# A change to a kernel

A Trainium2 kernel in raw Bass. Each change is traced through the code before it is run; then its result is given, and at the end why.

## The inputs

From the reference program:

~~~python
kernel_name = 'mk_adj_ffn_d1_adj_r2_e1c5f3'
_drawn_inputs = setup_inputs
def setup_inputs(seed: int=0):
    np.random.seed(seed)
    _w = jnp.asarray
    def _rec_inputs():
        import jax
        import jax.numpy as jnp
        _gk = jax.random.key(seed)
        x = -0.0002928 + 1 * jax.random.normal(jax.random.fold_in(_gk, 1), (4096, 256), jnp.float32)
        _w = (1.0 + jnp.arange(4096, dtype=jnp.float32)) ** (-0.5)
        _w = _w / _w.mean()
        _pij = jnp.clip(0.000976562 * _w[:, None] * _w[None, :], 0.0, 1.0)
        _a = jax.random.uniform(jax.random.fold_in(_gk, 2), (4096, 4096)) < _pij
        _a = jnp.logical_or(_a, jnp.eye(4096, dtype=bool))
        _af = _a.astype(jnp.float32)
        _af = _af * jax.random.uniform(jax.random.fold_in(_gk, 3), (4096, 4096), jnp.float32, 0.05, 1)
        adj = _af
        return (x, adj)
    x, adj = _rec_inputs()
    def _L0_gnn_setup():
        import jax, jax.numpy as jnp
        import numpy as np
        N = 4096
        IN_C = 256
        OUT_C = 256
        key = jax.random.key(seed)
        k1, k2, k3 = jax.random.split(key, 3)
        x = jax.random.normal(k1, (N, IN_C), dtype=jnp.float32)
        adj = jax.random.uniform(k2, (N, N), dtype=jnp.float32)
        w = jax.random.uniform(k3, (IN_C, OUT_C), dtype=jnp.float32)
        return {'x': x, 'adj': adj, 'w': w}
    _L0_gnn_all = _L0_gnn_setup()
    _L0_gnn_in = {k: v for k, v in _L0_gnn_all.items() if k in ('w',)}
    del _L0_gnn_all
    def _L0_ffn_setup():
        import jax, jax.numpy as jnp
        import numpy as np
        B, S, H, E, K = (8, 2048, 256, 8, 2)
        key = jax.random.key(seed)
        ks = jax.random.split(key, 7)
        s_h = 1.0 / np.sqrt(H)
        s_2h = 1.0 / np.sqrt(2 * H)
        return {'x': jax.random.normal(ks[0], (B, S, H), dtype=jnp.float32), 'gate_w': jax.random.uniform(ks[1], (H, E), minval=-s_h, maxval=s_h, dtype=jnp.float32), 'gate_b': jax.random.uniform(ks[2], (E,), minval=-s_h, maxval=s_h, dtype=jnp.float32), 'w1': jax.random.uniform(ks[3], (E, H, 2 * H), minval=-s_h, maxval=s_h, dtype=jnp.float32), 'b1': jax.random.uniform(ks[4], (E, 2 * H), minval=-s_h, maxval=s_h, dtype=jnp.float32), 'w2': jax.random.uniform(ks[5], (E, 2 * H, H), minval=-s_2h, maxval=s_2h, dtype=jnp.float32), 'b2': jax.random.uniform(ks[6], (E, H), minval=-s_2h, maxval=s_2h, dtype=jnp.float32)}
    _L0_ffn_all = _L0_ffn_setup()
    _L0_ffn_in = {k: v for k, v in _L0_ffn_all.items() if k in ('gate_w', 'gate_b', 'w1', 'b1', 'w2', 'b2')}
    del _L0_ffn_all
    return {'x': x, 'adj': adj, 'L0_gnn_w': _L0_gnn_in['w'], 'L0_ffn_gate_w': _L0_ffn_in['gate_w'], 'L0_ffn_gate_b': _L0_ffn_in['gate_b'], 'L0_ffn_w1': _L0_ffn_in['w1'], 'L0_ffn_b1': _L0_ffn_in['b1'], 'L0_ffn_w2': _L0_ffn_in['w2'], 'L0_ffn_b2': _L0_ffn_in['b2']}
def setup_inputs(seed=0):
    import zlib
    import numpy as np
    out = dict(_drawn_inputs(seed))
    spreads = {}
    factors = {'L0_ffn_gate_b': 3.717, 'L0_ffn_b1': 8.0, 'L0_ffn_b2': 7.128}
    for name, (base, spread) in spreads.items():
        noise = np.random.default_rng([zlib.crc32(name.encode()), seed]).standard_normal(out[name].shape)
        drawn = base * np.exp(spread * noise) if base else spread * noise
        out[name] = jnp.asarray(drawn.astype(out[name].dtype))
    for name, factor in factors.items():
        out[name] = (out[name] * factor).astype(out[name].dtype)
    return out
~~~

## The kernel

This version passes the check below. Parts that the changes do not touch are left out, as marked.

~~~python
from contextlib import ExitStack
import concourse.bass as bass
from concourse import mybir
F32 = mybir.dt.float32
F32R = mybir.dt.float32r
BF16 = mybir.dt.bfloat16
I32 = mybir.dt.int32
U32 = mybir.dt.uint32
ALU = mybir.AluOpType
ACT = mybir.ActivationFunctionType
AX = mybir.AxisListType
P = 128
N = 4096
C = 256
KC = C // P
NT = N // P
BW = 512
SUB = BW // P
NB = N // BW
NPAIR = NB // 2
PT = 2 * SUB
RING = 4
EARLY = 6
SUM_LAG = 3
YT = 2
NY = NT // YT
EPS = 1e-5
DEG, BOTH, PROD = "deg", "both", "prod"
def plan():
    deg = [[(DEG, jp, t, s) for jp in range(t, NPAIR) for s in range(4)] for t in range(NPAIR)] + [[]]
    steps = []
    left = deg[0] + deg[1][:4]
    for t in range(NPAIR):
        both = [(BOTH, jp, t, s) for jp in range(t) for s in range(4)]
        before = left + both if t < 2 else spread(both[:-4], left) + both[-4:]
        ahead = deg[t + 1][4:] if t == 0 else deg[t + 1]
        now = len(ahead) if t == NPAIR - 2 else len(ahead) // 2
        after = spread([(PROD, t, ip, s) for ip in range(t + 1) for s in range(4)], ahead[:now])
        left = ahead[now:]
        steps.append((before, after))
    return steps
def spread(pieces, others):
    out, k = [], 0
    for n, piece in enumerate(pieces):
        out.append(piece)
        while k < len(others) and (k + 1) * len(pieces) <= (n + 1) * len(others):
            out.append(others[k])
            k += 1
    return out
E = 8
F = 512
KF = F // P
SLOTS = 2 * NT + E - 1
PAD_ROW = 2 * N
FAR = 3.0e38
CW = 2 * NT
WIDTHS = dict(ident=P, before=P, lane=P, tile=SLOTS, expert=E, step=NT, column=CW, row=1)
def const_slices():
    at, out = 0, {}
    for name, width in WIDTHS.items():
        out[name] = slice(at, at + width)
        at += width
    return out, at
class Chain:
    def __init__(self, eng, sem):
        self.eng, self.sem, self.base, self.n = eng, sem, 0, 0
    def step(self, ins):
        self.n += 1
        ins.then_inc(self.sem, 1)
        self.eng.wait_ge(self.sem, self.base + self.n)
class Block:
    def __init__(self, n, kind, t, jp, ip, s, n_deg, n_both, n_prod):
        self.n, self.kind, self.t, self.jp, self.ip, self.s = n, kind, t, jp, ip, s
        self.j, self.strip, self.i = 2 * jp + s % 2, s // 2, 2 * ip + s // 2
        self.slot, self.load = n % RING, n // RING + 1
        self.multiplies = kind != DEG
        self.n_deg, self.n_both, self.n_prod = n_deg, n_both, n_prod
        self.halved = kind == DEG and ip < 2
def blocks_of(steps):
    out, n, n_deg, n_both, n_prod = [], 0, 0, 0, 0
    for t, parts in enumerate(steps):
        both = []
        for part in parts:
            row = []
            for kind, jp, ip, s in part:
                row.append(Block(n, kind, t, jp, ip, s, n_deg, n_both, n_prod))
                n += 1
                n_deg += kind == DEG
                n_both += kind == BOTH
                n_prod += kind != DEG
            both.append(row)
        out.append(both)
    return out
def graph_layer(nc, ctx, x, adj, adj_rows, w, gate_w, gate_b, const, rows, consts, at_const, acc, lg,
                weights):
    steps = blocks_of(plan())
    every = [b for step in steps for part in step for b in part]
    at = {b.n: b for b in every}
    last_t = NPAIR - 1
    def sb(name, shape, dt=F32):
        return ctx.enter_context(nc.sbuf_tensor(name, shape, dt))
    def ps(name, shape):
        return ctx.enter_context(nc.psum_tensor(name, shape, F32))
    def sem(name):
        return ctx.enter_context(nc.semaphore(name))
# ... lines 106 to 108 left out
    z = sb("z", [P, PT, C])
    raw = sb("raw", [P, RING, SUB, BW])
    parts_a = w2l.rearrange("p e k c -> p (e k c)").rearrange("p (h n a i) -> p h n a i", h=2, n=2, a=SUB)
    ar, al = parts_a[:, 0], parts_a[:, 1]
    sum_a = sb("sum_a", [P, NT, NPAIR])
    sum_v = sb("sum_v", [P, 2, 2, BW])
    sum_p = sb("sum_p", [P, 2, 2, BW])
    w_raw = sb("w_raw", [P, KC, C])
    wr = sb("wr", [P, KC, C], F32R)
# ... lines 118 to 131 left out
    ee_end = ee + xe
    tail_slot = every[-4].slot
    x_end = raw[:, tail_slot, :, :]
    early = [raw[:, (tail_slot + 1 + n // 2) % RING, 2 * (n % 2):2 * (n % 2) + 2, :].rearrange("p a i -> p (a i)")
             for n in range(EARLY)]
    xh = [sum_v[:, k // 2, k % 2, :] for k in range(4)]
    xht = [sum_p[:, k // 2, k % 2, :] for k in range(4)]
    ps_prod = ps("ps_prod", [P, 2, SUB, C])
    ps_x = ps("ps_x", [P, 2, BW])
# ... lines 141 to 145 left out
    ident = consts[:, at_const["ident"]]
    x_loaded = [sem(f"x_loaded{i}") for i in range(NPAIR)]
    raw_loaded = [sem(f"raw_loaded{i}") for i in range(RING)]
    ones_set = sem("ones_set")
    w_high = sem("w_high")
# ... lines 151 to 162 left out
    summed_a = sem("summed_a")
    halved = sem("halved")
    summed_v = sem("summed_v")
    summed_p = sem("summed_p")
    folded_p = sem("folded_p")
    folded = sem("folded")
    deg_made = sem("deg_made")
    deg_inv = sem("deg_inv")
# ... lines 171 to 197 left out
    BP = PT // YT
    adj_rows_v = adj_rows.rearrange("(b r p) (jp j) -> b jp p r j", r=2, p=P, jp=NPAIR)
    def rows_added(b):
        return [p.n_prod for p in every if p.kind == PROD and p.t == last_t][0] // 2 + b * YT // SUB + 1
    def n_both(t):
        return sum(b.kind == BOTH for b in every if b.t <= t)
    def n_sums(t):
        return max(b.n_deg + 1 for b in every if b.kind == DEG and b.ip == t)
    block = ctx.enter_context(nc.Block())
    @block.sync
    def _(sp):
        def load_x(t):
            sp.dma_start(acc[:, t * PT:(t + 1) * PT, :], x_pair[t]).then_inc(x_loaded[t], 16)
        def store_rows(pair):
            for q in range(BP):
                b = pair * BP + q
                sp.wait_ge(xh_ready, b + 1)
                sp.dma_start(rows_v[b], xh[q].rearrange("p (t c) -> p t c", t=YT)).then_inc(rows_stored[q], 16)
        load_x(0)
        sp.dma_start(w_raw[:, :, :], w.rearrange("(k p) c -> p k c", p=P)).then_inc(w_loaded, 16)
        sp.dma_start(consts[:, :], const).then_inc(const_loaded, 16)
        for b in every:
            if b.n >= RING:
                old = at[b.n - RING]
                if old.kind == DEG:
                    sp.wait_ge(summed_a, old.n_deg + 1)
                if old.kind == BOTH:
                    sp.wait_ge(summed_v, old.n_both + 1)
                    sp.wait_ge(summed_p, old.n_both + 1)
                if old.multiplies:
                    sp.wait_ge(a_low, old.n_prod + 1)
            if b.kind == DEG:
                sp.dma_start(raw[:, b.slot, :, :].rearrange("p (r a) j -> p r (a j)", r=2),
                             adj_rows_v[b.ip * SUB + b.s, b.jp]).then_inc(raw_loaded[b.slot], 16)
            else:
                sp.dma_start(raw[:, b.slot, :, :], adj[b.j, b.i]).then_inc(raw_loaded[b.slot], 16)
            if b.n in (0, 1, 2):
                load_x(b.n + 1)
            if b.n == RING:
                sp.dma_start(gw[:, :, :], gate_w.rearrange("(k p) e -> p k e", p=P)).then_inc(gate_loaded, 16)
                sp.dma_start(gb[:, 0, :], gate_b.partition_broadcast(P)).then_inc(gate_loaded, 16)
            if b.kind == PROD and b.t == last_t and b.ip >= 2 and b.s == 3:
                store_rows(b.ip - 2)
        sp.wait_ge(a_low, every[-4].n_prod + 1)
        sp.dma_start(x_end.rearrange("p a i -> p (a i)").rearrange("p (t c) -> p t c", c=C), x_pair[last_t]
                     ).then_inc(x_end_loaded, 16)
        store_rows(NPAIR - 2)
        sp.wait_ge(block_done, every[-1].n_prod + 1)
        for n in range(EARLY):
            weights.load(sp, n, early[n])
        store_rows(NPAIR - 1)
        for q in range(4):
            sp.wait_ge(rows_stored[q], 16 * NPAIR)
    @block.gpsimd
    def _(pool):
        pool.memset(ones[:, :], 1.0).then_inc(ones_set, 1)
        for b in every:
            if b.halved:
                pool.wait_ge(raw_loaded[b.slot], 16 * b.load)
                halves = raw[:, b.slot, :, :].rearrange("p (r a) j -> p r a j", r=2)
                pool.tensor_tensor(halves[:, :, 0, :], halves[:, :, 0, :], halves[:, :, 1, :], ALU.add
                                   ).then_inc(halved, 1)
        for t in range(1, NPAIR):
            for b in steps[t][0]:
                if b.kind != BOTH:
                    continue
                pool.wait_ge(raw_loaded[b.slot], 16 * b.load)
                out = sum_p[:, b.strip, :, :]
                src = raw[:, b.slot, 2:4, :]
                if b.n_both:
                    pool.wait_ge(summed_p, b.n_both)
                if b.jp == 0 and b.s % 2 == 0:
                    if b.t > 1:
                        pool.wait_ge(folded, b.t - 1)
                    pool.tensor_copy(out, src).then_inc(summed_p, 1)
                else:
                    pool.tensor_tensor(out, out, src, ALU.add).then_inc(summed_p, 1)
            pool.wait_ge(summed_p, n_both(t))
            pool.tensor_tensor(sum_p[:, :, 0, :], sum_p[:, :, 0, :], sum_p[:, :, 1, :], ALU.add
                               ).then_inc(folded_p, 1)
        def load(b):
            if b >= 2:
                pool.wait_ge(relu_added, b - 1)
            pool.dma_start(xe[b % 2].rearrange("p (t c) -> p t c", t=YT), x_v[b]).then_inc(xe_loaded[b % 2], 16)
        pool.wait_ge(z_added, NPAIR)
        load(0)
        load(1)
        for b in range(NY - BP):
            pool.wait_ge(xe_loaded[b % 2], 16 * (b // 2 + 1))
            pool.wait_ge(e_ready, b + 1)
            for n in range(b * YT, (b + 1) * YT):
                last = pool.tensor_scalar(acc[:, n, :], acc[:, n, :], 0.0, dinv[:, n:n + 1], ALU.max, ALU.mult)
            last.then_inc(relu_made, 1)
            pool.wait_ge(relu_made, b + 1)
            a = acc[:, b * YT:(b + 1) * YT, :].rearrange(flat)
            pool.tensor_tensor(a, a, xe[b % 2], ALU.add).then_inc(relu_added, 1)
            if b + 2 < NY - BP:
                load(b + 2)
        for n in range(EARLY):
            weights.low_part(pool, n, early[n])
    @block.scalar
    def _(act):
        def xt_high_part(b):
            act.wait_ge(xt_made, b + 1)
            if b >= 2:
                act.wait_ge(y_made, b - 1)
            act.activation(xtr[:, b % 2, :], ps_x[:, b % 2, :], ACT.Copy).then_inc(xt_high, 1)
        def y_high_part(b):
            act.wait_ge(y_made, b + 1)
            act.activation(zr[:, b * YT:(b + 1) * YT, :].rearrange(flat), ps_y[:, b % 2, :],
                           ACT.Copy).then_inc(y_high, 1)
        def a_high_part(b):
            act.wait_ge(raw_loaded[b.slot], 16 * b.load)
            if b.n_prod >= 2:
                act.wait_ge(block_done, b.n_prod - 1)
            act.activation(ar[:, b.n_prod % 2, :, :], raw[:, b.slot, :, :], ACT.Copy).then_inc(a_high, 1)
        def sum_rows(b):
            if b.halved:
                act.wait_ge(halved, b.n_deg + 1)
            else:
                act.wait_ge(raw_loaded[b.slot], 16 * b.load)
            for k in range(2):
                tile = b.ip * PT + b.s * 2 + k
                half = raw[:, b.slot, 2 * k:2 * k + (1 if b.halved else 2), :]
                last = act.activation(half, half, ACT.Copy, accum_out=sum_a[:, tile, b.jp:b.jp + 1])
            last.then_inc(summed_a, 1)
        def degree_root(t):
            act.wait_ge(deg_inv, t + 1)
            act.activation(rs[:, 1, :], rs[:, 0, :], ACT.Sqrt).then_inc(deg_root, 1)
        def z_high_part(t):
            act.wait_ge(dinv_ready, t + 1)
            for i in range(PT):
                n = t * PT + i
                last = act.activation(zr[:, n, :], z[:, i, :], ACT.Copy, scale=dinv[:, n:n + 1])
                if i % SUB == SUB - 1:
                    last.then_inc(z_high, 1)
        def exps(b):
            act.wait_ge(acc_added, rows_added(b))
            e, used = (ee[b % 2], b - 1) if b < NY - BP else (ee_end[b % BP], NY - BP)
            if b >= 2:
                act.wait_ge(x2_ready, used)
            for i in range(YT):
                n = b * YT + i
                last = act.activation(e[:, i * C:(i + 1) * C], acc[:, n, :], ACT.Exp, scale=dinv[:, n:n + 1])
            last.then_inc(e_ready, 1)
        def row_root(pair, inv, root):
            act.wait_ge(inv, pair + 1)
            act.activation(rs[:, 1, :], rs[:, 0, :], ACT.Sqrt).then_inc(root, 1)
        def turned_rows(pair, batches):
            for q in batches:
                b = pair * BP + q
                act.wait_ge(xh_turned, b + 1)
                if pair:
                    act.wait_ge(logits_made, b - BP + 1)
                act.activation(xht[q], ps_x[:, q % 2, :], ACT.Copy).then_inc(xht_ready, 1)
        act.wait_ge(w_loaded, 16)
        act.activation(wr[:, :, :], w_raw[:, :, :], ACT.Copy).then_inc(w_high, 1)
        first = list(steps[0][0])
        row_root(0, var_inv, var_root)
        for b in range(1, NY + 2):
            if b % BP == 3 and b // BP + 1 < NPAIR:
                row_root(b // BP + 1, var_inv, var_root)
            if b <= NY:
                xt_high_part(b - 1)
            if b >= 2:
                y_high_part(b - 2)
            if b >= SUM_LAG and first[0].ip == 0:
                sum_rows(first.pop(0))
        while first[0].ip == 0:
            sum_rows(first.pop(0))
        for t, (before, after) in enumerate(steps):
            rest = before if t else first
            if t == 0:
                degree_root(t)
            for n, b in enumerate(rest):
                if t == 0 and n == 1:
                    z_high_part(t)
                if b.kind == DEG:
                    sum_rows(b)
                else:
                    a_high_part(b)
            if t:
                degree_root(t)
                z_high_part(t)
            for b in after:
                if b.kind == DEG:
                    sum_rows(b)
                    continue
                pair = b.ip - 1
                last_rows = t == last_t and b.ip
                if last_rows and b.s == 0:
                    exps(pair * BP)
                    exps(pair * BP + 1)
                if last_rows and b.s == 2:
                    exps(pair * BP + 2)
                    exps(pair * BP + 3)
                if t == last_t and b.ip >= 2 and b.s >= 2:
                    turned_rows(b.ip - 2, (0, 1) if b.s == 2 else (2, 3))
                a_high_part(b)
                if last_rows and b.s == 3:
                    row_root(pair, var2_inv, var2_root)
        turned_rows(last_t - 1, range(BP))
        for q in range(BP):
            exps(last_t * BP + q)
        for n in range(EARLY):
            weights.high_part(act, n, early[n])
        row_root(last_t, var2_inv, var2_root)
        turned_rows(last_t, range(BP))
    @block.vector
    def _(dve):
        chain = Chain(dve, v_step)
        step = chain.step
        def newton(out, a, r, tmp, ready=None):
            step(dve.tensor_tensor(tmp, r, r, ALU.mult))
            step(dve.tensor_tensor(tmp, tmp, a, ALU.mult))
            step(dve.tensor_scalar(tmp, tmp, -0.5, 1.5, ALU.mult, ALU.add))
            last = dve.tensor_tensor(out, r, tmp, ALU.mult)
            if ready:
                last.then_inc(ready, 1)
            else:
                step(last)
        def statistics(t, tiles):
            for i in tiles:
                last = dve.bn_stats(stats[:, i, :], acc[:, t * PT + i, :])
            return last
        def variances(t, inv):
            for i in range(PT):
                last = dve.bn_aggr(mv[:, t * PT + i, :], stats[:, i, :])
            step(last)
            step(dve.tensor_scalar(rs[:, 2, :], mv[:, t * PT:(t + 1) * PT, 1], EPS, None, ALU.add))
            dve.reciprocal(rs[:, 0, :], rs[:, 2, :]).then_inc(inv, 1)
        def deviations(t, root):
            dve.wait_ge(root, t + 1)
            newton(rstd[:, t * PT:(t + 1) * PT], rs[:, 2, :], rs[:, 1, :], rs[:, 0, :], rstd_ready)
        def normalise(b):
            dve.wait_ge(rstd_ready, b // BP + 1)
            for i in range(b * YT, (b + 1) * YT):
                last = dve.tensor_scalar(acc[:, i, :], acc[:, i, :], mv[:, i, 0:1], rstd[:, i:i + 1],
                                         ALU.subtract, ALU.mult)
            last.then_inc(xn_ready, 1)
        def xt_low_part(b):
            dve.wait_ge(xt_high, b + 1)
            dve.tensor_tensor(xtl[:, b % 2, :], ps_x[:, b % 2, :], xtr[:, b % 2, :].bitcast(F32),
                              ALU.subtract).then_inc(xt_low, 1)
        def y_low_part(b):
            dve.wait_ge(y_high, b + 1)
            rows_ = slice(b * YT, (b + 1) * YT)
            dve.tensor_tensor(zl[:, rows_, :].rearrange(flat), ps_y[:, b % 2, :],
                              zr[:, rows_, :].rearrange(flat).bitcast(F32), ALU.subtract).then_inc(y_low, 1)
        def sum_block(b):
            dve.wait_ge(raw_loaded[b.slot], 16 * b.load)
            out = sum_v[:, b.strip, :, :]
            src = raw[:, b.slot, 0:2, :]
            if b.n_both:
                dve.wait_ge(summed_v, b.n_both)
            if b.jp == 0 and b.s % 2 == 0:
                if b.t > 1:
                    dve.wait_ge(deg_made, b.t - 1)
                dve.tensor_copy(out, src).then_inc(summed_v, 1)
            else:
                dve.tensor_tensor(out, out, src, ALU.add).then_inc(summed_v, 1)
        def fold(t):
            dve.wait_ge(summed_v, n_both(t))
            step(dve.tensor_tensor(sum_v[:, :, 0, :], sum_v[:, :, 0, :], sum_v[:, :, 1, :], ALU.add))
            dve.wait_ge(folded_p, t)
            dve.tensor_tensor(sum_v[:, :, 0, :], sum_v[:, :, 0, :], sum_p[:, :, 0, :], ALU.add).then_inc(folded, 1)
        pending = []
        strips = [0]
        def add_strip():
            b = pending.pop(0)
            dve.wait_ge(block_done, b.n_prod + 1)
            if strips[0]:
                dve.wait_ge(acc_added, strips[0])
            strips[0] += 1
            out = acc[:, b.i * SUB:(b.i + 1) * SUB, :]
            if b.kind == BOTH and b.jp == 0:
                dve.tensor_copy(out, ps_prod[:, b.strip, :, :]).then_inc(acc_added, 1)
            else:
                dve.tensor_tensor(out, ps_prod[:, b.strip, :, :], out, ALU.add).then_inc(acc_added, 1)
        def a_low_part(b):
            dve.wait_ge(a_high, b.n_prod + 1)
            k = b.n_prod % 2
            dve.tensor_tensor(al[:, k, :, :], raw[:, b.slot, :, :], ar[:, k, :, :].bitcast(F32),
                              ALU.subtract).then_inc(a_low, 1)
            if pending and pending[0].n_prod + 2 <= b.n_prod:
                add_strip()
            if b.s % 2 == 1:
                pending.append(b)
        def z_whole(t):
            pair = slice(t * PT, (t + 1) * PT)
            if t:
                dve.wait_ge(z_added, t)
            step(dve.tensor_tensor(z[:, :, :], zr[:, pair, :].bitcast(F32), zl[:, pair, :].bitcast(F32), ALU.add))
        def degrees(t):
            dve.wait_ge(summed_a, n_sums(t))
            step(dve.tensor_reduce(rs[:, 2, :], sum_a[:, t * PT:(t + 1) * PT, t:], AX.X, ALU.add))
            step(dve.tensor_scalar(rs[:, 2, :], rs[:, 2, :], 1.0, None, ALU.add))
            if t:
                dve.wait_ge(deg_made, t)
                step(dve.tensor_tensor(rs[:, 2, :], rs[:, 2, :], ps_x[:, 0, 0:PT], ALU.add))
            dve.reciprocal(rs[:, 0, :], rs[:, 2, :]).then_inc(deg_inv, 1)
            dve.wait_ge(deg_root, t + 1)
            newton(dinv[:, t * PT:(t + 1) * PT], rs[:, 2, :], rs[:, 1, :], rs[:, 0, :], dinv_ready)
        def z_low_part(t):
            for half in range(2):
                dve.wait_ge(z_high, 2 * t + half + 1)
                for i in range(half * SUB, (half + 1) * SUB):
                    n = t * PT + i
                    last = dve.scalar_tensor_tensor(zl[:, n, :], z[:, i, :], dinv[:, n:n + 1],
                                                    zr[:, n, :].bitcast(F32), ALU.mult, ALU.subtract)
                last.then_inc(z_low, 1)
        def add_z(t):
            if strips[0]:
                dve.wait_ge(acc_added, strips[0])
            for i in range(PT):
                n = t * PT + i
                if t:
                    last = dve.scalar_tensor_tensor(acc[:, n, :], z[:, i, :], dinv[:, n:n + 1], acc[:, n, :],
                                                    ALU.mult, ALU.add)
                else:
                    last = dve.tensor_scalar(acc[:, n, :], z[:, i, :], dinv[:, n:n + 1], None, ALU.mult)
            last.then_inc(z_added, 1)
            dve.wait_ge(z_added, t + 1)
        def x2(b):
            a = acc[:, b * YT:(b + 1) * YT, :].rearrange(flat)
            e = ee[b % 2]
            if b < NY - BP:
                dve.wait_ge(relu_added, b + 1)
            else:
                dve.wait_ge(relu_end, b - (NY - BP) + 1)
                e = ee_end[b % BP]
            dve.scalar_tensor_tensor(a, e, 1.0, a, ALU.min, ALU.add).then_inc(x2_ready, 1)
        def relu_x(b):
            a = acc[:, b * YT:(b + 1) * YT, :].rearrange(flat)
            dve.wait_ge(e_ready, b + 1)
            for n in range(b * YT, (b + 1) * YT):
                last = dve.tensor_scalar(acc[:, n, :], acc[:, n, :], 0.0, dinv[:, n:n + 1], ALU.max, ALU.mult)
            step(last)
            dve.tensor_tensor(a, a, x_end[:, b % BP, :], ALU.add).then_inc(relu_end, 1)
        def normalise_rows(pair):
            for q in range(BP):
                b = pair * BP + q
                if pair:
                    dve.wait_ge(rows_stored[q], 16 * pair)
                    dve.wait_ge(xh_turned, b - BP + 1)
                for i in range(YT):
                    n = b * YT + i
                    last = dve.tensor_scalar(xh[q][:, i * C:(i + 1) * C], acc[:, n, :], mv[:, n, 0:1],
                                             rstd[:, n:n + 1], ALU.subtract, ALU.mult)
                last.then_inc(xh_ready, 1)
        def deviations2(pair):
            step(statistics(pair, range(PT)))
            variances(pair, var2_inv)
            deviations(pair, var2_root)
            dve.wait_ge(rstd_ready, NPAIR + pair + 1)
        dve.wait_ge(w_high, 1)
        dve.tensor_tensor(wl[:, :, :], w_raw[:, :, :], wr[:, :, :].bitcast(F32), ALU.subtract).then_inc(w_low, 1)
# ... lines 555 to 559 left out
        def prepare(b):
            pair, phase = b // BP + 1, b % BP
            if pair == NPAIR or b >= NY:
                return
            if phase == 0:
# ... lines 565 to 573 left out
        for b in range(1, NY + 2):
# ... lines 575 to 580 left out
            prepare(b)
        for t, (before, after) in enumerate(steps):
            z_whole(t)
            if t:
                both = [b for b in before if b.multiplies]
                for b in both[:-2]:
                    sum_block(b)
                    a_low_part(b)
                sum_block(both[-2])
                sum_block(both[-1])
                fold(t)
                for b in both[-2:]:
                    a_low_part(b)
            degrees(t)
            z_low_part(t)
            for b in after:
                if b.kind == DEG:
                    continue
                pair = b.ip - 1
                a_low_part(b)
                if b.ip == 0 and b.s == 1:
                    add_z(t)
                if t == last_t and b.ip:
                    if b.s == 0:
                        x2(pair * BP)
# ... lines 606 to 611 left out
                    if b.s == 3:
                        deviations2(pair)
                        normalise_rows(pair)
        while pending:
            add_strip()
        dve.wait_ge(x_end_loaded, 16)
# ... lines 618 to 629 left out
    def _(pe):
        def transposes(b):
            pe.wait_ge(xn_ready, b + 1)
            if b >= 2:
                pe.wait_ge(xt_low, b - 1)
            for i in range(YT):
                for k in range(KC):
                    at_ = (i * KC + k) * P
                    last = pe.transpose(ps_x[:, b % 2, at_:at_ + P], acc[:, b * YT + i, k * P:(k + 1) * P], ident)
            last.then_inc(xt_made, 1)
        def y_tiles(b):
# ... lines 641 to 643 left out
            for i in range(YT):
                for k in range(KC):
                    at_ = (i * KC + k) * P
                    hi, lo = (v[:, b % 2, at_:at_ + P] for v in (xtr, xtl))
                    for q, (lhs, rhs) in enumerate(((hi, wr), (hi, wl), (lo, wr))):
                        last = pe.matmul(ps_y[:, b % 2, i * C:(i + 1) * C], lhs, rhs[:, k, :],
                                         start=(i == 0 and k == 0 and q == 0), stop=(k == KC - 1 and q == 2),
                                         skip_group_check=True)
            last.then_inc(y_made, 1)
        def product_group(first, added, j_tile, between=None):
            for s in range(4):
                strip, half = s // 2, s % 2
                pe.wait_ge(a_low, first + (s + 1))
                if half == 0 and added is not None:
                    pe.wait_ge(acc_added, added + strip)
                for i in range(SUB):
                    for sub in range(SUB):
# ... lines 661 to 671 left out
        def degrees(t):
            pe.wait_ge(folded, t)
            for i in range(PT):
                part = sum_v[:, i // SUB, 0, i % SUB * P:(i % SUB + 1) * P]
                last = pe.matmul(ps_x[:, 0, i:i + 1], part, ones[:, :], start=True, stop=True)
            last.then_inc(deg_made, 1)
        def turn_rows(first, batches):
            for q in batches:
                pe.wait_ge(xh_ready, first + (q + 1))
                if q >= 2:
                    pe.wait_ge(xht_ready, first + (q - 1))
                for m in range(YT * KC):
                    last = pe.transpose(ps_x[:, q % 2, m * P:(m + 1) * P], xh[q][:, m * P:(m + 1) * P], ident)
                last.then_inc(xh_turned, 1)
        def row_logits(first, batches):
            for q in batches:
                pe.wait_ge(xht_ready, first + (q + 1))
                for i in range(YT):
                    out = ps_y[:, 0, bass.ds((first + q) * (YT * E) + i * E, E)]
                    for k in range(KC):
                        m = i * KC + k
                        last = pe.matmul(out, xht[q][:, m * P:(m + 1) * P], gw[:, k, :],
                                         start=(k == 0), stop=(k == KC - 1), skip_group_check=True)
                last.then_inc(logits_made, 1)
        def logits_step(first, s):
            if s:
                row_logits(first, (2 * s - 2, 2 * s - 1))
            if s < 2:
                turn_rows(first, (2 * s, 2 * s + 1))
# ... lines 701 to 709 left out
        for t, (before, after) in enumerate(steps):
# ... lines 711 to 720 left out
            product_group(base, base // 2 - 1 if t else None, t * PT,
                          lambda s: pe.wait_ge(z_low, 2 * t + 2) if s == 0 else None)
            if 0 < t < last_t:
                with pe.Fori(0, t) as g:
# ... lines 725 to 734 left out
class Weights:
    COUNT = 2 * E
    def __init__(self, nc, ctx, w1, w2):
        self.nc, self.ctx, self.w1, self.w2 = nc, ctx, w1, w2
        self.w1r, self.w1l = self.tensor("w1r", KC, F), self.tensor("w1l", KC, F)
        self.w2r, self.w2l = None, self.tensor("w2l", KF, C)
        self.loaded = [ctx.enter_context(nc.semaphore(f"weights_loaded{n}")) for n in range(self.COUNT)]
        self.high_ready = ctx.enter_context(nc.semaphore("weights_high_ready"))
        self.low_ready = ctx.enter_context(nc.semaphore("weights_low_ready"))
    def tensor(self, name, chunks, width):
        return self.ctx.enter_context(self.nc.sbuf_tensor(name, [P, E, chunks, width], F32R))
    def parts(self, n):
        high, low = (self.w1r, self.w1l) if n < E else (self.w2r, self.w2l)
        return high[:, n % E].rearrange("p k f -> p (k f)"), low[:, n % E].rearrange("p k f -> p (k f)")
    def load(self, sp, n, buffer):
        src = self.w1[n] if n < E else self.w2[n - E]
        sp.dma_start(buffer.rearrange("p (k f) -> p k f", f=src.shape[1]), src.rearrange("(k p) f -> p k f", p=P)
                     ).then_inc(self.loaded[n], 16)
    def high_part(self, act, n, buffer):
        act.wait_ge(self.loaded[n], 16)
        act.activation(self.parts(n)[0], buffer, ACT.Copy).then_inc(self.high_ready, 1)
    def low_part(self, pool, n, buffer):
        high, low = self.parts(n)
        pool.wait_ge(self.high_ready, n + 1)
        pool.tensor_tensor(low, buffer, high.bitcast(F32), ALU.subtract).then_inc(self.low_ready, 1)
def route(nc, ctx, weights, b1, consts, at, lg, wts, ids, dst, tile_expert, b1a, b1_loaded):
    def sb(name, shape, dt=F32):
        return ctx.enter_context(nc.sbuf_tensor(name, shape, dt))
    def ps(name, shape):
        return ctx.enter_context(nc.psum_tensor(name, shape, F32))
    def sem(name):
        return ctx.enter_context(nc.semaphore(name))
    STAGES = 4
    stage = [b1a[:, 2 * k:2 * k + 2, :].rearrange("p e f -> p (e f)") for k in range(STAGES)]
    GROUP = 8
# ... lines 770 to 807 left out
    def K(name):
        return consts[:, at[name]]
    block = ctx.enter_context(nc.Block())
    @block.gpsimd
    def _(pool):
        pool.memset(ones[:, :], 1.0).then_inc(ones2_set, 1)
        pool.memset(keep[:, :, :], 1.0).then_inc(ones2_set, 1)
        pool.wait_ge(ones2_set, 2)
        pool.memset(keep[:, :, 0:1], 0.0).then_inc(ones2_set, 1)
        for n in range(EARLY, Weights.COUNT):
            weights.low_part(pool, n, stage[n % STAGES])
    @block.sync
    def _(sp):
        for n in range(EARLY, Weights.COUNT):
            if n >= EARLY + STAGES:
                sp.wait_ge(weights.low_ready, n - STAGES + 1)
            weights.load(sp, n, stage[n % STAGES])
        sp.wait_ge(weights.low_ready, Weights.COUNT)
        sp.dma_start(b1a[:, :, :], b1.rearrange("e f -> (e f)").partition_broadcast(P)).then_inc(b1_loaded, 16)
    @block.scalar
    def _(act):
        act.wait_ge(diff_ready, 1)
        act.activation(col[:, 3, :], col[:, 2, :], ACT.Exp).then_inc(exp_ready, 1)
        matrices = list(range(EARLY, Weights.COUNT))
        for g in range(CW // GROUP):
            for n in matrices[:2 if g < 2 else 1]:
                weights.high_part(act, matrices.pop(0), stage[n % STAGES])
            act.wait_ge(equal_ready, g + 1)
            if g >= 2:
                act.wait_ge(hot_used, g - 1)
            act.activation(hot_q[:, g % 2, :, 1, :], equal[:, g % 2], ACT.Copy, scale=K("row")
                           ).then_inc(row_ready, 1)
        for n in matrices:
            weights.high_part(act, n, stage[n % STAGES])
    @block.vector
    def _(dve):
        ch = Chain(dve, v_chain)
        step = ch.step
        def over_e(ap):
            return ap.unsqueeze(2).broadcast_to([P, NT, E])
        def over_t(ap):
            return ap.unsqueeze(1).broadcast_to([P, NT, E])
# ... lines 850 to 852 left out
        idx = over_t(K("expert"))
        def pick(src, top, hot):
            step(dve.tensor_reduce(top, src, AX.X, ALU.max))
            step(dve.tensor_tensor(cand[:, :, :], src, over_e(top), ALU.is_equal))
            step(dve.scalar_tensor_tensor(cand[:, :, :], cand[:, :, :], -float(E), idx, ALU.mult, ALU.add))
            step(dve.tensor_reduce(col[:, 7, :], cand[:, :, :], AX.X, ALU.min))
            step(dve.tensor_tensor(hot, cand[:, :, :], over_e(col[:, 7, :]), ALU.is_equal))
# ... lines 860 to 896 left out
            def spread_over(ap, width):
                return ap[:, columns].unsqueeze(2).broadcast_to([P, GROUP, width])
# ... lines 899 to 925 left out
    def _(pe):
        pe.wait_ge(mask_ready, 1)
        pe.wait_ge(ones2_set, 1)
        flat = mask[:, :, :].rearrange("p t e -> p (t e)")
        pe.matmul(ps_cnt[:, :, :].rearrange("p t e -> p (t e)"), K("before"), flat, start=True, stop=True)
        pe.matmul(ps_tot[:, :, :].rearrange("p t e -> p (t e)"), ones[:, :], flat, start=True,
                  stop=True).then_inc(counts_ready, 1)
        for g in range(CW // GROUP):
            pe.wait_ge(hot_ready, g + 1)
            pe.wait_ge(row_ready, g + 1)
            for c in range(GROUP):
                last = pe.matmul(ps_ids[:, :, :].rearrange("p h q -> p (h q)"), hot_r[:, g % 2, c, :],
                                 hot_q[:, g % 2, c].rearrange("p h q -> p (h q)"), start=(g == 0 and c == 0),
                                 stop=(g == CW // GROUP - 1 and c == GROUP - 1), skip_group_check=True)
            last.then_inc(hot_used, 1)
class TileExperts:
    def __init__(self, eng, table, first, end):
        self.eng, self.table, self.first, self.end, self.known = eng, table, first, end, {}
    def around(self, n, q):
        self.n, self.q = n, q
        return self
    def of(self, step):
        n = self.n + step
        if n not in self.known:
            self.known[n] = self.eng.value_load(self.table[0:1, bass.ds(self.q + step, 1)], min_val=0,
                                                max_val=E - 1)
        return self.known[n]
    def ahead(self):
        if self.first <= self.n + 1 < self.end:
            self.of(1)
def experts(nc, ctx, b1a, b1_loaded, b2, rows, parts, consts, at, ids, dst, tile_expert, weights):
    def sb(name, shape, dt=F32):
        return ctx.enter_context(nc.sbuf_tensor(name, shape, dt))
    def ps(name, shape):
        return ctx.enter_context(nc.psum_tensor(name, shape, F32))
    def sem(name):
        return ctx.enter_context(nc.semaphore(name))
    UNROLL = 8
    RG = 4
# ... lines 965 to 990 left out
    def is_int(q):
        return isinstance(q, int)
    def stages(eng, stage):
        bodies = (SLOTS - 4) // UNROLL
        first = 3 + UNROLL * bodies
# ... lines 996 to 1006 left out
    def _(sp):
        sp.wait_ge(xg_loaded[0], 16)
        sp.dma_start(b2a[:, :, :], b2.rearrange("e f -> (e f)").partition_broadcast(P)).then_inc(b2_loaded, 16)
    @block.gpsimd
    def _(pool):
        def gather(q):
            if q >= RG:
                pool.wait_ge(xg_turned, q - RG + 1)
            pool.indirect_dma_start(xg[:, q % RG, :], None, rows,
                                    bass.IndirectOffsetOnAxis(ap=ids[:, q:q + 1].bitcast(U32), axis=0)
                                    ).then_inc(xg_loaded[q % RG], 16)
        def scatter(q):
            pool.wait_ge(o_ready, q + 1)
            if q >= 1:
                pool.wait_ge(yo_stored[1 - q % 2], 16 * ((q + 1) // 2))
            pool.indirect_dma_start(parts,
                                    bass.IndirectOffsetOnAxis(ap=dst[:, q:q + 1].bitcast(U32), axis=0),
                                    yo[:, q % 2, :], None).then_inc(yo_stored[q % 2], 16)
        for q in range(RG):
            gather(q)
        for q in range(SLOTS):
            scatter(q)
            if q + RG < SLOTS:
                gather(q + RG)
        pool.wait_ge(yo_stored[0], 16 * ((SLOTS + 1) // 2))
        pool.wait_ge(yo_stored[1], 16 * (SLOTS // 2))
    @block.scalar
    def _(act):
        def stage(q, k4, known):
            k = k4 % 2
            if not is_int(q) or q + 1 < SLOTS:
                act.wait_ge(xg_turned, q + 2)
                if not is_int(q) or q >= 0:
                    act.wait_ge(h_made, q + 1)
                act.activation(xgr[:, :], ps_xt[:, 0, 0:C], ACT.Copy).then_inc(xg_high, 1)
            if not is_int(q) or 0 <= q < SLOTS:
                act.wait_ge(h_turned, q + 1)
                if not is_int(q) or q >= 2:
                    act.wait_ge(o_made, q - 1)
                act.activation(hr[:, k, :], ps_ht[:, k, :], ACT.Relu).then_inc(h_high, 1)
        stages(act, stage)
    @block.vector
    def _(dve):
        def stage(q, k4, known):
            k = k4 % 2
            if not is_int(q) or 0 <= q < SLOTS:
                e = known.of(0)
                dve.wait_ge(h_made, q + 1)
                if is_int(q) and q == 0:
                    dve.wait_ge(b1_loaded, 16)
                if not is_int(q) or q >= 1:
                    dve.wait_ge(h_turned, q)
                dve.tensor_tensor(h[:, :], ps_h[:, k, :], b1a[:, bass.ds(e, 1), :].rearrange("p e f -> p (e f)"),
                                  ALU.add).then_inc(h_ready, 1)
            if not is_int(q) or q + 1 < SLOTS:
                dve.wait_ge(xg_high, q + 2)
                dve.tensor_tensor(xgl[:, :], ps_xt[:, 0, 0:C], xgr[:, :].bitcast(F32),
                                  ALU.subtract).then_inc(xg_low, 1)
            known.ahead()
            if not is_int(q) or q >= 1:
                e = known.of(-1)
                dve.wait_ge(o_made, q)
                if is_int(q) and q == 1:
                    dve.wait_ge(b2_loaded, 16)
                if not is_int(q) or q >= 3:
                    dve.wait_ge(yo_stored[1 - k], q * 8 - (8 if k else 16))
                dve.tensor_tensor(yo[:, 1 - k, :], ps_o[:, 1 - k, 0:C],
                                  b2a[:, bass.ds(e, 1), :].rearrange("p e f -> p (e f)"),
                                  ALU.add).then_inc(o_ready, 1)
            if not is_int(q) or 0 <= q < SLOTS:
                dve.wait_ge(h_high, q + 1)
                dve.scalar_tensor_tensor(hl[:, k, :], ps_ht[:, k, :], 0.0, hr[:, k, :].bitcast(F32),
                                         ALU.max, ALU.subtract).then_inc(h_low, 1)
        stages(dve, stage)
    @block.tensor
    def _(pe):
        ident = consts[:, at["ident"]]
        def stage(q, k4, known):
            k = k4 % 2
            if not is_int(q) or 0 <= q < SLOTS:
                e = known.of(0)
                pe.wait_ge(xg_low, q + 1)
                if not is_int(q) or q >= 2:
                    pe.wait_ge(h_ready, q - 1)
                for c in range(KC):
                    hi, lo = xgr[:, c * P:(c + 1) * P], xgl[:, c * P:(c + 1) * P]
                    mh, ml = (v[:, bass.ds(e, 1), c, :].rearrange("p e f -> p (e f)") for v in (weights.w1r, weights.w1l))
                    for n, (lhs, rhs) in enumerate(((hi, mh), (hi, ml), (lo, mh))):
                        last = pe.matmul(ps_h[:, k, :], lhs, rhs, start=(c == 0 and n == 0),
                                         stop=(c == KC - 1 and n == 2))
                last.then_inc(h_made, 1)
            known.ahead()
            if not is_int(q) or q + 1 < SLOTS:
                n = q + 1
                g = (k4 + 1) % RG
                pe.wait_ge(xg_loaded[g], n * 4 + (16 - 4 * g))
                if not is_int(q) or q >= 0:
                    pe.wait_ge(xg_low, n)
                for c in range(KC):
                    last = pe.transpose(ps_xt[:, 0, c * P:(c + 1) * P], xg[:, g, c * P:(c + 1) * P], ident)
                last.then_inc(xg_turned, 1)
            if not is_int(q) or q >= 1:
                e = known.of(-1)
                pe.wait_ge(h_low, q)
                if not is_int(q) or q >= 3:
                    pe.wait_ge(o_ready, q - 2)
                for c in range(KF):
                    hi, lo = hr[:, 1 - k, c * P:(c + 1) * P], hl[:, 1 - k, c * P:(c + 1) * P]
                    mh, ml = (v[:, bass.ds(e, 1), c, :].rearrange("p e f -> p (e f)") for v in (weights.w2r, weights.w2l))
                    for n, (lhs, rhs) in enumerate(((hi, mh), (hi, ml), (lo, mh))):
                        last = pe.matmul(ps_o[:, 1 - k, 0:C], lhs, rhs, start=(c == 0 and n == 0),
                                         stop=(c == KF - 1 and n == 2))
                last.then_inc(o_made, 1)
            if not is_int(q) or 0 <= q < SLOTS:
                pe.wait_ge(h_ready, q + 1)
                if not is_int(q) or q >= 2:
                    pe.wait_ge(h_low, q - 1)
                for c in range(KF):
                    last = pe.transpose(ps_ht[:, k, c * P:(c + 1) * P], h[:, c * P:(c + 1) * P], ident)
                last.then_inc(h_turned, 1)
        stages(pe, stage)
def combine(nc, ctx, parts, out, acc, wts):
    def sem(name):
        return ctx.enter_context(nc.semaphore(name))
    CT = 4
    y = ctx.enter_context(nc.sbuf_tensor("y", [P, 2, 2, CT, C], F32))
    o = ctx.enter_context(nc.sbuf_tensor("o", [P, 2, CT, C], F32))
# ... lines 1134 to 1140 left out
    NBATCH = NT // CT
    def store(act, b):
        act.wait_ge(out_ready, b + 1)
        act.dma_start(out_v[b], o[:, b % 2, :, :]).then_inc(o_stored[b % 2], 16)
    block = ctx.enter_context(nc.Block())
    @block.sync
    def _(sp):
        for b in range(NBATCH):
            if b >= 2:
                sp.wait_ge(out_ready, b - 1)
            for k in range(2):
                sp.dma_start(y[:, b % 2, k, :, :], parts_v[k, b]).then_inc(y_loaded[b % 2], 16)
    @block.scalar
    def _(act):
        for b in range(NBATCH):
            act.wait_ge(y_loaded[b % 2], 32 * (b // 2 + 1))
            if b >= 2:
                act.wait_ge(o_stored[b % 2], 16 * (b // 2))
            for i in range(CT):
                last = act.activation(o[:, b % 2, i, :], y[:, b % 2, 1, i, :], ACT.Copy, bias=-1.0,
                                      scale=wts[:, 1, b * CT + i:b * CT + i + 1])
            last.then_inc(second, 1)
            if b:
                store(act, b - 1)
        store(act, NBATCH - 1)
        for k in range(2):
            act.wait_ge(o_stored[k], 16 * (NBATCH // 2))
    @block.vector
    def _(dve):
        for b in range(NBATCH):
            dve.wait_ge(y_loaded[b % 2], 32 * (b // 2 + 1))
            for i in range(CT):
                t = b * CT + i
                last = dve.scalar_tensor_tensor(acc[:, t, :], y[:, b % 2, 0, i, :], wts[:, 0, t:t + 1],
                                                acc[:, t, :], ALU.mult, ALU.add)
            last.then_inc(first_added, 1)
            dve.wait_ge(first_added, b + 1)
            dve.wait_ge(second, b + 1)
            ov = o[:, b % 2, :, :]
            dve.tensor_tensor(ov, ov, acc[:, b * CT:(b + 1) * CT, :], ALU.add).then_inc(out_ready, 1)
def graph_then_experts(nc, x, adj, adj_rows, w, gate_w, gate_b, w1, b1, w2, b2, const, out):
    at, width = const_slices()
    rows = nc.dram_tensor("rows", [N, C], F32, kind="Internal").ap()
    parts = nc.dram_tensor("parts", [2 * N + P, C], F32, kind="Internal").ap()
    with ExitStack() as whole:
        def sb(ctx, name, shape, dt=F32):
            return ctx.enter_context(nc.sbuf_tensor(name, shape, dt))
# ... lines 1188 to 1194 left out
        with ExitStack() as until_combine:
# ... lines 1196 to 1201 left out
            b1_loaded = until_combine.enter_context(nc.semaphore("b1_loaded"))
# ... lines 1203 to 1208 left out
def constants():
    import numpy as np
    lane = np.arange(P)
    table = dict(ident=np.eye(P), before=lane[:, None] < lane[None, :], lane=lane, tile=np.arange(SLOTS),
                 expert=np.arange(E), step=P * np.arange(NT), column=1 + np.arange(CW), row=lane[:, None])
    parts = [np.broadcast_to(table[name], (P, width)) for name, width in WIDTHS.items()]
    return np.ascontiguousarray(np.concatenate(parts, 1).astype(np.float32))
def kernel(**inputs):
# ... lines 1217 to 1228 left out
    args = [nc.dram_tensor(name, v.shape, mybir.dt.from_np(v.dtype), kind="ExternalInput").ap()
            for name, v in arrays.items()]
    args.append(nc.dram_tensor("out_0", (N, C), F32, kind="ExternalOutput").ap())
# ... lines 1232 to 1235 left out
~~~

## The check

Each version is built for the chip and then run in the instruction-level simulator with its race detector on. The run must end, and the outputs must be finite and agree with the reference within bounds. A version can fail by a data race, a semaphore race, a deadlock, NaN or inf, wrong values, a read of memory that it has not written, or a refusal by the build. The simulator fills memory that was never written with NaN and refuses most reads of bytes that still belong to an earlier tile.

## Change 1, to the kernel above

~~~diff
--- before.py
+++ after.py
@@ -29,12 +29,15 @@
 def plan():
     deg = [[(DEG, jp, t, s) for jp in range(t, NPAIR) for s in range(4)] for t in range(NPAIR)] + [[]]
     steps = []
-    left = deg[0] + deg[1][:4]
+    left = deg[0]
     for t in range(NPAIR):
         both = [(BOTH, jp, t, s) for jp in range(t) for s in range(4)]
-        before = left + both if t < 2 else spread(both[:-4], left) + both[-4:]
-        ahead = deg[t + 1][4:] if t == 0 else deg[t + 1]
-        now = len(ahead) if t == NPAIR - 2 else len(ahead) // 2
+        if t < 2:
+            before = spread(both, left[:4]) + left[4:] if t else left
+        else:
+            before = spread(both[:-4], left) + both[-4:]
+        ahead = deg[t + 1]
+        now = (4, len(ahead) // 2, len(ahead), 0)[t]
         after = spread([(PROD, t, ip, s) for ip in range(t + 1) for s in range(4)], ahead[:now])
         left = ahead[now:]
         steps.append((before, after))
@@ -361,17 +364,15 @@
                 xt_high_part(b - 1)
             if b >= 2:
                 y_high_part(b - 2)
-            if b >= SUM_LAG and first[0].ip == 0:
+            if b >= SUM_LAG and first:
                 sum_rows(first.pop(0))
-        while first[0].ip == 0:
+        while first:
             sum_rows(first.pop(0))
         for t, (before, after) in enumerate(steps):
-            rest = before if t else first
             if t == 0:
                 degree_root(t)
-            for n, b in enumerate(rest):
-                if t == 0 and n == 1:
-                    z_high_part(t)
+                z_high_part(t)
+            for b in before if t else ():
                 if b.kind == DEG:
                     sum_rows(b)
                 else:
~~~

### Trace

1. The diff, hunk by hunk.
 - `plan()`, initial list: `left` shrinks from `deg[0] + deg[1][:4]` (20 blocks) to `deg[0]` (16).
 - `plan()`, `before`: at t = 1 the four BOTH blocks are now spread with four leftover DEG blocks, and the remaining leftovers follow. At t = 0 it is `left`. For t >= 2 it is unchanged.
 - `plan()`, `ahead` and `now`: `ahead` is the whole of `deg[t + 1]`, and `now` is (4, half, all, 0).
 - ScalarE: `first` is drained while it is non-empty, not while `ip == 0`.
 - ScalarE: `z_high_part(0)` follows `degree_root(0)` directly, and the t = 0 loop over `rest` goes away.
 - Touched through the numbering: the slots of `raw`, and the counts that are waited for on `raw_loaded`, `summed_a`, `halved`, `summed_v`, `summed_p` and `a_low`.

2. The old block order. `deg` has 16, 12, 8, 4 and 0 entries. At t = 0 `before` has 20 DEG blocks, `ahead` 8 and `now` 4, so `after` is P D P D P D P D and four are left. At t = 1 `before` is four DEG blocks and then four BOTH blocks. Thus every block of `deg[0]` and `deg[1]` stood ahead of the first BOTH block.

3. The new block order. At t = 0 `before` is n = 0..15, all from `deg[0]`. `ahead` is the 12 of `deg[1]`, `now` is 4, and `after` is n = 16..23, alternating PROD and DEG (17, 19, 21, 23 are DEG). `left` keeps 8. At t = 1 `both` has 4 and `spread(both, left[:4]) + left[4:]` gives n = 24 B, 25 D, 26 B, 27 D, 28 B, 29 D, 30 B, 31 D, then 32..35 D. At t = 1 `now` is 8 // 2 = 4, at t = 2 it is all 4, at t = 3 it is 0 of 0; these equal the old values. The totals stay 40 DEG, 24 BOTH and 40 PROD, which is 104, so `tail_slot` from `every[-4]` is still slot 100 % 4 = 0.

4. ScalarE at t = 0. Does draining `first` completely break a popped index or an order? `first` has 16 blocks, all with `ip == 0`. The loop over b = 1..17 pops from b = 3 on, which is 15 blocks, and `while first:` pops the last one. The guard `and first` stops an empty index. `degrees(0)` on VectorE waits `summed_a >= n_sums(0)`; the greatest `n_deg + 1` with ip 0 is 16, and 16 sums have been issued by then. It increments `deg_inv`, for which `degree_root(0)` waits, and after `deg_root` makes `dinv_ready`, for which `z_high_part(0)` waits. That chain closes with no later block in it.

5. Slot release of the ring for n = 16..27. SP loads n only after n - 4 is released. For a DEG block that is `summed_a >= old.n_deg + 1`, for a PROD block `a_low >= old.n_prod + 1`. Loading n = 20 needs a_low of the PROD at n = 16, which needs `a_high`, and ScalarE reaches that in `after`. Loading n = 24 needs a_low of the PROD at n = 20; n = 25 needs the sum of DEG 21; n = 26 needs PROD 22; n = 27 needs DEG 23. None of those needs gpsimd's later section, only its halving of 21 and 23, whose data is loaded. So loads up to n = 27 can be issued.

6. Slot release for n = 28. The old block is n = 24, a BOTH block, so SP runs `sp.wait_ge(summed_v, old.n_both + 1)` and `sp.wait_ge(summed_p, old.n_both + 1)`. `n_both` of block 24 is 0, so both wait for 1. It also waits `a_low` for the same block. Who increments `summed_p`? Only gpsimd, in its loop `for t in range(1, NPAIR)`, with `pool.tensor_copy(out, src).then_inc(summed_p, 1)` for the first block.

7. Does gpsimd reach that line? Its program first runs `for b in every: if b.halved:` to the end, and each trip starts with `pool.wait_ge(raw_loaded[b.slot], 16 * b.load)`. `halved` is `kind == DEG and ip < 2`; the DEG tuples carry t in the `ip` place, so all of `deg[0]` and `deg[1]` are halved. By step 3 those are n = 0..15, 17, 19, 21, 23, 25, 27, 29, 31, 32..35. This loop is not altered by the diff, and a wait in an engine's stream holds back what stands behind it.

8. The numbers of the stall. gpsimd halves n = 25 (slot 1, load 7, raw_loaded[1] >= 112) and n = 27 (slot 3, load 7, also 112), which are loaded. Its next halved block is n = 29: slot 1, load 29 // 4 + 1 = 8, so it waits `raw_loaded[1] >= 128`. The increment that lifts it from 112 to 128 belongs to the DMA of n = 29, which SP issues after n = 28 in the same program. SP stands at n = 28, waiting `summed_p >= 1`. `summed_p` is 0 until gpsimd leaves the halving loop. Each waits for the other.

9. Can another engine break this ring? `raw_loaded[1]` is raised only by SP's load of a block in slot 1. `summed_p` is raised only by gpsimd's sums at t >= 1. VectorE raises `summed_v` to 1 from block 24 and a_low follows through ScalarE's `a_high`, so these two waits of SP can pass, but `summed_p` cannot. No DMA timing or engine speed matters; the cycle closes on every schedule.

10. The old order against the same lines. There, all 28 halved blocks had n below the first BOTH block, and the blocks that freed their slots were DEG or PROD, released by `summed_a` or `a_low`. No load of a halved block waited for `summed_p`, which is why gpsimd could finish its first loop.

11. The remaining places. ScalarE at t = 1 runs `before` in order, so block 24 gets `a_high_part` and block 25 `sum_rows` with `halved >= 21`: `n_deg` of block 25 is 16 + 4 = 20, and gpsimd's 21st halving is that block, so the count agrees. VectorE's `degrees(1)` waits `n_sums(1)` = 28, consistent with the new order had it been reached. VectorE's list `both` filters by `multiplies`, so interleaving does not disturb `sum_block`. For `raw`, the sum of 25 rewrites its own slot in place and is ordered behind `halved`, so no race stands ahead of the stall. Nothing grows in SBUF or PSUM, and no operand form is new. The partly left out `product_group` and `prepare` do not raise `raw_loaded` for slot 1, nor can they let gpsimd pass its printed wait.

12. Weighing. One fault was found and it is certain: SP at block 28 waits for gpsimd's first BOTH sum, while gpsimd waits for block 29 to be loaded by SP. The waits before it are met with consistent counts, and nothing earlier in the changed lines gives a race or a bad value. The forecast is that the run stops in a deadlock in step t = 1.

Verdict before the run: it deadlocks (chance of passing: 2 in 100).

### Result

The version deadlocked.

~~~text
DeadlockException: Deadlock detected!
simulate(): machine quiescent with 44 timeline(s) still parked — deadlock:
  core 0 I-114: parked on SemWait { wait: SyncWait { sync_type: semaphore, id: 146, ant_name: Some("summed_p"), wait_mode: sem_ge_imm, wait_value: Some(1), wait_reg: None }, receive_overhead_ns: 0 }
  core 0 I-1471: parked on SemWait { wait: SyncWait { sync_type: semaphore, id: 125, ant_name: Some("raw_loaded0"), wait_mode: sem_ge_imm, wait_value: Some(128), wait_reg: None }, receive_overhead_ns: 11 }
  core 0 I-2735: parked on SemWait { wait: SyncWait { sync_type: semaphore, id: 148, ant_name: Some("folded"), wait_mode: sem_ge_imm, wait_value: Some(1), wait_reg: None }, receive_overhead_ns: 29 }
  core 0 I-405: parked on SemWait { wait: SyncWait { sync_type: semaphore, id: 126, ant_name: Some("raw_loaded1"), wait_mode: sem_ge_imm, wait_value: Some(128), wait_reg: None }, receive_overhead_ns: 35 }
[cut]
~~~

## Trying a fix

Steps 6 to 8 found it: I-114 is parked on `summed_p` 1 and I-405 on `raw_loaded1` 128; the printed list is cut. A repair needs gpsimd to halve and sum in block order, and to fold before halving block 32, whose slot waits behind VectorE's `fold`.

~~~diff
--- before.py
+++ after.py
@@ -255,12 +255,11 @@
     def _(pool):
         pool.memset(ones[:, :], 1.0).then_inc(ones_set, 1)
-        for b in every:
-            if b.halved:
-                pool.wait_ge(raw_loaded[b.slot], 16 * b.load)
-                halves = raw[:, b.slot, :, :].rearrange("p (r a) j -> p r a j", r=2)
-                pool.tensor_tensor(halves[:, :, 0, :], halves[:, :, 0, :], halves[:, :, 1, :], ALU.add
-                                   ).then_inc(halved, 1)
-        for t in range(1, NPAIR):
-            for b in steps[t][0]:
+        for t, (before, after) in enumerate(steps):
+            for b in before + after:
+                if b.halved:
+                    pool.wait_ge(raw_loaded[b.slot], 16 * b.load)
+                    halves = raw[:, b.slot, :, :].rearrange("p (r a) j -> p r a j", r=2)
+                    pool.tensor_tensor(halves[:, :, 0, :], halves[:, :, 0, :], halves[:, :, 1, :], ALU.add
+                                       ).then_inc(halved, 1)
                 if b.kind != BOTH:
                     continue
@@ -276,7 +275,8 @@
                 else:
                     pool.tensor_tensor(out, out, src, ALU.add).then_inc(summed_p, 1)
-            pool.wait_ge(summed_p, n_both(t))
-            pool.tensor_tensor(sum_p[:, :, 0, :], sum_p[:, :, 0, :], sum_p[:, :, 1, :], ALU.add
-                               ).then_inc(folded_p, 1)
+                if b.n_both + 1 == n_both(t):
+                    pool.wait_ge(summed_p, n_both(t))
+                    pool.tensor_tensor(sum_p[:, :, 0, :], sum_p[:, :, 0, :], sum_p[:, :, 1, :], ALU.add
+                                       ).then_inc(folded_p, 1)
         def load(b):
             if b >= 2:
~~~

Block 24 is now summed before block 29 is awaited, so SP passes block 28. The fold follows block 30, so VectorE can reach `a_low` of block 28 and free the slot for block 32. Halvings keep their order, so `halved` counts agree, and no buffer grows. The remaining risk is a second ring through the left-out tensor lines; their waits go by product counts, which are unchanged. Chance of passing: 88 in 100.

The patched version passed the check.

The run bears out that the order of gpsimd's stream was the fault; the patched version was not run on a chip. The patch cures it and keeps the new block order. It gives up halving blocks 31 to 35 ahead of the fold, which the ring needs for blocks 32 to 35 but not for block 31. Nor did a repair need full block order, as the try says: it needed the sum of block 24 before the halving of block 29, the sum of block 26 before that of block 31, and the fold before that of block 32. No run tested the fold's place alone. "their waits go by product counts" guesses at left-out lines, and the printed `pe.wait_ge(folded, t)` counts folds.

## Why change 1 failed

The rule comes from the code: each engine takes its stream in order, so two waits on different engines that each need an increment standing behind the other never end.

Before the change, the blocks of `deg[0]` and `deg[1]` all preceded the first BOTH block, n = 32, so gpsimd could finish its halving pass first.

A chip would hang too (not run): the Trainium skill's page on debugging hangs lists unsatisfiable semaphore waits as a cause.

The trace in hindsight. Steps 6 to 8 decided it, and they hold. Step 11's remark that `product_group` and `prepare` "do not raise `raw_loaded` for slot 1" rests partly on left-out lines; the result agrees with it. Step 11's counts for `degrees(1)` lay behind the stall; under the new block order they were first reached in the patched version, which passed with them unchanged.

To carry over. When a change reorders a shared list of blocks that several engines walk, check the order in which each engine's stream takes them, above all where an engine walks the list in separate passes: a ring slot's release must not depend on work that stands, in an engine's stream, behind a wait for a load queued behind that release.
